# Two transformer layers with attention, routed experts and quantized linear blocks

A Trainium2 kernel in raw Bass, and a series of changes to it. Each change is traced through the code, then its result is given.

The kernel holds eight batches of 512 rows in `x_all` and takes each through a first layer of sixteen causal heads and a routed feed-forward of `UNITS` units. A second part then works in two passes of four batches: three blocks of linear maps with dequantized, low-rank-corrected weights, followed by attention with four query heads and two key heads. TensorE projects, transposes and scores into eight PSUM banks; ScalarE makes copies, rounded high parts and exponentials; VectorE makes remainders, statistics, row maxima and residual sums; Pool makes masks, inverse square roots and the softmax divisions. The sync engine issues the loads, spreads row sums and expert weights through DRAM, and stores the finished rows. Each engine runs its own instruction stream, and explicit semaphore counts order the streams against each other.

## The inputs

The reference program's inputs, by name, type and shape:

~~~text
L0_attn_x: float32 [8, 512, 128]
L0_attn_Q: float32 [64, 128, 16]
L0_attn_K: float32 [64, 128, 16]
L0_attn_V: float32 [64, 128, 16]
L0_attn_W: float32 [128, 64, 16]
L0_ffn_router_weight: float32 [32, 128]
L0_ffn_e_score_bias: float32 [32]
L0_ffn_gate_up_proj: float32 [32, 128, 128]
L0_ffn_down_proj: float32 [32, 128, 64]
L0_ffn_shared_gate_w: float32 [128, 128]
L0_ffn_shared_up_w: float32 [128, 128]
L0_ffn_shared_down_w: float32 [128, 128]
L1_attn_norm_w: float32 [128]
L1_attn_Wq: float32 [128, 128]
L1_attn_Wk: float32 [128, 64]
L1_attn_Wv: float32 [128, 64]
L1_attn_Wo: float32 [128, 128]
L1_attn_gate: float32 []
L1_attn_log_temperature: float32 []
L1_ffn_qweights: int32 [6, 128, 128]
L1_ffn_scales: float32 [6, 128, 8]
L1_ffn_biases: float32 [6, 128]
L1_ffn_lora_a: float32 [6, 32, 128]
L1_ffn_lora_b: float32 [6, 128, 32]
L1_ffn_ln_gamma: float32 [3, 128]
L1_ffn_ln_beta: float32 [3, 128]
~~~

## The kernel

This version passes the check below. Parts that the changes do not touch are left out, as marked.

~~~python
from contextlib import ExitStack
import concourse.bass as bass
from concourse import mybir
F32 = mybir.dt.float32
F32R = mybir.dt.float32r
BF16 = mybir.dt.bfloat16
I32 = mybir.dt.int32
U32 = mybir.dt.uint32
ACT = mybir.ActivationFunctionType
ALU = mybir.AluOpType
AX = mybir.AxisListType.X
P = 128
B, T, D = 8, 512, 128
TILES = T // P
H0, DQ = 16, 64
PAIRS = H0 // 2
E, I, TOPK = 32, 64, 6
UNITS = 1 + E // 2
H1, KV1, HD1 = 4, 2, 32
QKV1 = (H1 + 2 * KV1) * HD1
R, GROUP, NLIN = 32, 16, 6
BLOCKS = NLIN // 2
EPS = 1e-5
EPS_RMS = 1e-6
EPS_L2 = 1e-12
NORM_MIN = 1e-12
NEG = -1e30
GONE = -3e38
TAKEN = 3e38
SCALE0 = (DQ / D) / DQ
OUT0 = 1.0 / H0
G = 4
ROUNDS0 = B * PAIRS
TT = B * TILES
LNS = 1 + BLOCKS
STEPS = BLOCKS * G
CHUNKS = [[3], [2, 0], [1]]
NCH = len(CHUNKS)
SCORE_BANK = [0, 2, 0]
SCORE_COL = {3: 0, 2: 0, 0: 384, 1: 0}
TURNS = 5
VHALVES = H0 * DQ // 512
FILLS = TILES * VHALVES
RROWS = 4
CROWS = 3
ROUNDS1 = B * 2
PROB = {3: 0, 2: 512, 0: 896, 1: 1024}
HALF = 1280
# ... lines 49 to 53 left out
class Chain:
    def __init__(self, eng, sem, base):
        self.eng, self.sem, self.base, self.n = eng, sem, base, 0
    def step(self, ins):
        ins.then_inc(self.sem, 1)
        self.n += 1
        self.eng.wait_ge(self.sem, self.base + self.n)
        return self
def build(nc, a, out_dram):
    with ExitStack() as ctx:
        def sb(name, shape, dt=F32):
            return ctx.enter_context(nc.sbuf_tensor(name, shape, dt))
        def sem(name):
            return ctx.enter_context(nc.semaphore(name))
        x_all = sb("x_all", [P, B, TILES, D])
        v_all = sb("v_all", [P, TILES, H0 * DQ])
        with ExitStack() as first:
            wqkv_hi = first.enter_context(nc.sbuf_tensor("wqkv_hi", [P, 3, PAIRS, P], F32R))
            with ExitStack() as raw:
                wqkv_raw = raw.enter_context(nc.sbuf_tensor("wqkv_raw", [P, 3, PAIRS, P], F32))
            wqkv_lo = first.enter_context(nc.sbuf_tensor("wqkv_lo", [P, 3, PAIRS, P], F32R))
# ... lines 75 to 97 left out
        hide1 = sb("hide1", [P, HD1], BF16)
        mhalf = sb("mhalf", [P, TT])
        stats = sb("stats", [P, TT, 6])
        mv = sb("mv", [P, TT, 2])
        var = sb("var", [P, TT])
        rstd = sb("rstd", [P, TT])
        xn = sb("xn", [P, TILES, D])
        spread = xn
# ... lines 106 to 113 left out
        probs = sb("probs", [P, 2 * HALF])
        rrow = sb("rrow", [P, RROWS, T])
        pt = sb("pt", [P, 2, TILES, TILES, P])
        yt = sb("yt", [P, PAIRS, T])
        rl, rexp, comb = (sb(n, [P, TILES, E]) for n in ("rl", "rexp", "comb"))
        comb_et = rexp[:, :, :].rearrange("p t e -> p (t e)").rearrange("p (e t) -> p t e", t=TILES)
        combt = comb[:, :, :].rearrange("p t e -> p (t e)")
        rinv0_rows = rl[0:PAIRS * 2 * TILES, :, :].rearrange("p t e -> p (t e)")
        corr, left = (sb(n, [P, TILES, E + 2]) for n in ("corr", "left"))
        route_sum = sb("route_sum", [P, 2, TILES])
        crow = sb("crow", [P, CROWS, T])
        sg = sb("sg", [P, 2, T])
        hm = sb("hm", [P, 2, T])
        rsmall = sb("rsmall", [P, 2, TT])
        top8 = sb("top8", [P, TILES, 8])
        table_out = sb("table_out", [P, 1])
        nmean = sb("nmean", [P, TT])
        nmr = sb("nmr", [P, TT])
        ss1 = sb("ss1", [P, G, TILES * (H1 + KV1)])
        rn1 = sb("rn1", [P, G, TILES * (H1 + KV1)])
        with ExitStack() as first:
            gu_hi = first.enter_context(nc.sbuf_tensor("gu_hi", [P, UNITS, 2 * P], F32R))
            with ExitStack() as raw:
                gu_raw = raw.enter_context(nc.sbuf_tensor("gu_raw", [P, UNITS, 2 * P], F32))
            gu_lo = first.enter_context(nc.sbuf_tensor("gu_lo", [P, UNITS, 2 * P], F32R))
        room0 = sb("room0", [P, UNITS * 2 * P])
        room1 = sb("room1", [P, UNITS * 2 * P])
        mv_b = mv[:, :, :].rearrange("p (b t) s -> p b t s", t=TILES)
        rstd_b = rstd[:, :].rearrange("p (b t) -> p b t", t=TILES)
        flat_pt = pt[:, :, :, :, :].rearrange("p h j t q -> p (h j t q)")
        flat_yt = yt[:, :, :].rearrange("p n t -> p (n t)")
        qw = probs[:, 0:NLIN * D].rearrange("p (n d) -> p n d", n=NLIN).bitcast(I32)
        qs, bias_raw = (probs[:, k * NLIN * D:(k + 1) * NLIN * D].rearrange("p (n d) -> p n d", n=NLIN) for k in (1, 2))
        la, lb = (flat_pt[0:R, k * NLIN * D:(k + 1) * NLIN * D].rearrange("p (n d) -> p n d", n=NLIN) for k in (0, 1))
        lora = flat_pt[:, 2 * NLIN * D:3 * NLIN * D]
        room = [v_all[:, :, :].rearrange("p t n -> p (t n)"), room0[:, :], room1[:, :], flat_yt]
        def rows(v):
            return v.rearrange("p (t n) -> p t n", t=TILES)
# ... lines 152 to 158 left out
        QK = (H1 + KV1) * HD1
        sq1 = [rows(room[g][:, 6 * T:6 * T + TILES * QK]) for g in range(G)]
        psum = ctx.enter_context(nc.psum_tensor("psum", [P, 8, 512], F32))
        bank = [psum[:, i, :] for i in range(8)]
        TURN_BANK = [4, 5, 4, 5, 4]
        SUMS = bank[5]
        ACC = bank[7]
        UNIT_BANKS = [bank[0:2], bank[2:4]]
        def qk_banks(n):
            return (bank[4], bank[5]) if n < ROUNDS0 and n % PAIRS == 0 else (bank[6], bank[7])
        def rows1_bank(g):
            return bank[4] if g == G - 1 else bank[7]
        x_loaded = [sem(f"x_loaded{i}") for i in range(B)]
        wqkv_loaded = [sem(f"wqkv_loaded{i}") for i in range(3)]
        router_loaded = sem("router_loaded")
        gu_loaded = sem("gu_loaded")
        w1_room = sem("w1_room")
        w1_loaded = sem("w1_loaded")
        w1_taken = sem("w1_taken")
        w_loaded = sem("w_loaded")
        ident_ready = sem("ident_ready")
        mask_ready = sem("mask_ready")
        pool_setup = sem("pool_setup")
        wqkv_hi_ready = sem("wqkv_hi_ready")
        wqkv_lo_ready = sem("wqkv_lo_ready")
        rw_hi_ready = sem("rw_hi_ready")
        rw_lo_ready = sem("rw_lo_ready")
        gu_hi_ready = sem("gu_hi_ready")
        gu_lo_ready = sem("gu_lo_ready")
        act_setup = sem("act_setup")
        lora_done = sem("lora_done")
        lora_taken = sem("lora_taken")
        lin_ready = sem("lin_ready")
        dve_chain = sem("dve_chain")
        var_ready = sem("var_ready")
# ... lines 194 to 236 left out
        rows_done = sem("rows_done")
        rows_ready = sem("rows_ready")
        x1_var_ready = sem("x1_var_ready")
        x1_rstd_ready = sem("x1_rstd_ready")
# ... lines 241 to 253 left out
        h_ready = sem("h_ready")
        ffn_done = sem("ffn_done")
        ffn_ready = sem("ffn_ready")
        stored = sem("stored")
        sums = nc.dram_tensor("sums", (B, PAIRS, 2, TILES * P), F32).ap()
        weights = nc.dram_tensor("weights", (B, E, TILES * P), F32).ap()
        def max_count(n, c):
            return n * NCH + ([1, 2, 3] if n < ROUNDS0 and n % PAIRS == 0 else [1, 3, 2])[c]
        exp_count = max_count
        def turn_count(n, s):
            return n * TURNS + [1, 2, 5, 4, 3][s]
        def turned_rows(n):
            return pt1 if n >= ROUNDS0 and n % 2 else pt
        block = ctx.enter_context(nc.Block())
        x_v = a["x"].rearrange("b (t p) d -> b p t d", p=P)
        out_v = out_dram.rearrange("b (t p) d -> b p t d", p=P)
        GROUPS = B // G
        NORM_AFTER, STATS1_AFTER, ROWS_AFTER, LOGITS_AFTER, QK_AFTER, V_AFTER = 1, 3, 5, 7, 9, 12
        SUMS_AFTER = 6
        LORA_AFTER = 11
        GU_PIECES = [slice(0, 5), slice(5, 9), slice(9, 13), slice(13, UNITS)]
        WQKV_PIECES = [(slice(0, 2), slice(0, 1)), (slice(2, 3), slice(0, PAIRS)), (slice(0, 2), slice(1, PAIRS))]
        late_loads = [
            (down[:, :, :], a["down"]), (w_out0[:, :, :], a["w_out0"]),
            (wqkv1[:, :], a["wqkv1"]), (norm_w[:, :], a["norm_w"]), (wo1[:, :], a["wo1"]),
            (gate1[:, :], a["gate1"].partition_broadcast(P)), (temp1[:, 0:1], a["temp1"].partition_broadcast(P)),
            (bias_col[:, :], a["bias_col"]), (ln_g[:, :], a["ln_g"]), (ln_b[:, :], a["ln_b"]),
        ]
        W_LOADS = 16 * len(late_loads)
        w1_loads = [(qw, a["qw"]), (la, a["la"]), (lb, a["lb"]), (bias_raw, a["bias_row"].partition_broadcast(P))]
        w1_loads += [(qs[g * GROUP:(g + 1) * GROUP, :, :], a["qs"][g, :, :].partition_broadcast(GROUP)) for g in range(D // GROUP)]
        W1_LOADS = 16 * len(w1_loads)
        @block.sync
        def _(sp):
            def load_x(b):
                sp.dma_start(x_all[:, b, :, :], x_v[b, :, :, :]).then_inc(x_loaded[b], 16)
            wqkv_v = a["wqkv"].rearrange("p (a b n) -> p a b n", a=3, n=P)
            load_x(0)
            for i, (ab, pairs) in enumerate(WQKV_PIECES):
                sp.dma_start(wqkv_raw[:, ab, pairs, :], wqkv_v[:, ab, pairs, :]).then_inc(wqkv_loaded[i], 16)
                if i == 0:
                    sp.dma_start(rw_raw[:, :], a["router"]).then_inc(router_loaded, 16)
                    sp.dma_start(ebias[:, :], a["ebias"].partition_broadcast(P)).then_inc(router_loaded, 16)
            sp.dma_start(gu_raw[:, :, :], a["gu"]).then_inc(gu_loaded, 16)
            for dst, src in late_loads:
                sp.dma_start(dst, src).then_inc(w_loaded, 16)
            for b in range(1, B):
                load_x(b)
            def store_weights(b):
                sp.wait_ge(combt_ready, b + 1)
                sp.dma_start(weights[b, :, :].rearrange("e (t q) -> (e t) q", q=P), combt).then_inc(combt_stored, 16)
                sp.wait_ge(combt_stored, 16 * (b + 1))
            def spread_weights(b, u):
                m = b * (UNITS - 1) + u - 1
                if m >= CROWS:
                    sp.wait_ge(hm_ready, m - CROWS + 1)
                for h in range(2):
                    sp.dma_start(crow[h * I:(h + 1) * I, m % CROWS, :],
                                 weights[b, 2 * (u - 1) + h, :].partition_broadcast(I)).then_inc(crow_loaded[m % CROWS], 16)
            def store_sums(b):
                sp.wait_ge(rinv0_copied, b + 1)
                sp.dma_start(sums[b, :, :, :].rearrange("p h (t q) -> (p h t) q", q=P), rinv0_rows).then_inc(rinv0_stored, 16)
            def spread_sums0(b, p):
                n = b * PAIRS + p
                if n >= RROWS:
                    sp.wait_ge(y_divided, n - RROWS + 1)
                for h in range(2):
                    sp.dma_start(rrow[h * DQ:(h + 1) * DQ, p % RROWS, :], sums[b, p, h, :].partition_broadcast(DQ)).then_inc(rrow0_loaded[p % RROWS], 16)
            for b in range(B):
                store_weights(b)
                for u in range(1, 1 + CROWS):
                    spread_weights(b, u)
                store_sums(b)
                spread_weights(b, 1 + CROWS)
                sp.wait_ge(rinv0_stored, 16 * (b + 1))
                for p in range(RROWS):
                    spread_sums0(b, p)
                for u in range(2, UNITS):
                    if u + CROWS < UNITS:
                        spread_weights(b, u + CROWS)
                    if RROWS <= u - SUMS_AFTER + RROWS < PAIRS:
                        spread_sums0(b, u - SUMS_AFTER + RROWS)
                    if b == 0:
                        sp.wait_ge(y_done, PAIRS)
                        for dst, src in w1_loads[2 * (u - 2):2 * (u - 1)]:
                            sp.dma_start(dst, src).then_inc(w1_loaded, 16)
            for b in range(B):
                sp.wait_ge(rows_ready, b + 1)
                sp.dma_start(out_v[b, :, :, :], x_all[:, b, :, :]).then_inc(stored, 16)
            sp.wait_ge(stored, 16 * B)
        @block.gpsimd
        def _(pool):
            setup = Chain(pool, pool_setup, 0)
            pool.memset(mhalf[:, :], -0.5).then_inc(pool_setup, 1)
            setup.n += 1
            setup.step(pool.memset(ident[:, :], 0.0))
            pool.affine_select(out=ident[:, :], in_=ident[:, :], compare_op=ALU.not_equal, fill=1.0, base=0,
                               pattern=[[-1, P]], channel_multiplier=1).then_inc(ident_ready, 1)
            def inv_sqrt0(b):
                s = slice(b * TILES, (b + 1) * TILES)
                pool.wait_ge(var_ready, b + 1)
                pool.tensor_tensor(rstd[:, s], var[:, s], mhalf[:, s], ALU.pow).then_inc(rstd_ready, 1)
            def causal_pieces(later, hide, k):
                for h in range(P // k):
                    rows_h = slice(h * k, (h + 1) * k)
                    setup.step(pool.affine_select(out=later[rows_h, :, :], in_=later[rows_h, :, :], compare_op=ALU.is_ge, fill=1.0,
                                                  base=0, pattern=[[-k, P // k], [1, P]], channel_multiplier=-1))
                    setup.step(pool.affine_select(out=hide[rows_h, :], in_=hide[rows_h, :], compare_op=ALU.not_equal, fill=NEG,
                                                  base=0, pattern=[[-1, k]], channel_multiplier=1))
            setup.step(pool.memset(later0[:, :, :], 0.0))
            setup.step(pool.memset(hide0[:, :], 0.0))
            inv_sqrt0(0)
            causal_pieces(later0, hide0, DQ)
            pool.memset(corr[:, :, E:E + 2], GONE).then_inc(mask_ready, 1)
            def spread_sums1(n):
                pool.wait_ge(rinv_ready, ROUNDS0 + 2 * n + 2)
                if n:
                    pool.wait_ge(sums_turned, n)
                heads = rinv1[:, :].rearrange("p (h t) -> p t h", h=H1)
                pool.tensor_copy(spread[:, :, :].rearrange("p t (h m) -> p t h m", h=H1),
                                 heads.unsqueeze(3).to_broadcast([P, TILES, H1, HD1])).then_inc(spread_ready, 1)
            def divide_batch(b):
                for p in range(PAIRS):
                    n = b * PAIRS + p
                    pool.wait_ge(rrow0_loaded[n % RROWS], 32 * (n // RROWS + 1))
                    pool.wait_ge(y_ready, n + 1)
                    pool.tensor_tensor(yt[:, p, :], yt[:, p, :], rrow[:, p % RROWS, :], ALU.mult).then_inc(y_divided, 1)
            def split_gu(k):
                u = GU_PIECES[k]
                pool.wait_ge(gu_hi_ready, k + 1)
                pool.tensor_tensor(gu_lo[:, u, :], gu_raw[:, u, :], gu_hi[:, u, :].bitcast(F32), ALU.subtract).then_inc(gu_lo_ready, 1)
            for k in range(len(GU_PIECES)):
                split_gu(k)
            def second_layer_weights():
                setup.step(pool.memset(bias_on[:, :], 0.0))
                for part in range(3):
                    setup.step(pool.memset(bias_on[32 * part:32 * part + 1, :], 1.0))
                setup.step(pool.memset(later1[:, :, :], 0.0))
                setup.step(pool.memset(hide1[:, :], 0.0))
                causal_pieces(later1, hide1, HD1)
                pool.wait_ge(w1_loaded, W1_LOADS)
                for part in range(3):
                    rest = slice(32 * part, 32 * part + 32) if part else slice(0, P)
                    for k in range(part):
                        if k:
                            setup.step(pool.tensor_copy(bias_bf[rest, :, :], bias_raw[rest, :, :]))
                        setup.step(pool.tensor_tensor(bias_raw[rest, :, :], bias_raw[rest, :, :], bias_bf[rest, :, :], ALU.subtract))
                    setup.step(pool.tensor_copy(bias_bf[rest, :, :], bias_raw[rest, :, :]))
                setup.step(pool.tensor_copy(lin[:, :, :], qw))
                setup.step(pool.tensor_scalar(lin[:, :, :], lin[:, :, :], 1.0 / 7.5, -1.0, ALU.mult, ALU.add))
                setup.step(pool.tensor_tensor(lin[:, :, :], lin[:, :, :], qs, ALU.mult))
                pool.wait_ge(lora_taken, 2)
                pool.tensor_tensor(lin[:, :, :].rearrange("p i o -> p (i o)"), lin[:, :, :].rearrange("p i o -> p (i o)"), lora,
                                   ALU.add).then_inc(lin_ready, 1)
            def inv_sqrt1(b):
                s = slice(b * TILES, (b + 1) * TILES)
                pool.wait_ge(x1_var_ready, b + 1)
                setup.step(pool.tensor_tensor(rstd[:, s], var[:, s], mhalf[:, s], ALU.pow))
                pool.tensor_tensor(nmr[:, s], nmean[:, s], rstd[:, s], ALU.mult)
                setup.step(pool.tensor_tensor(rsmall[:, 1, s], rstd[:, s], rstd[:, s], ALU.mult))
                setup.step(pool.tensor_tensor(rsmall[:, 1, s], rsmall[:, 1, s], mv[:, s, 1], ALU.mult))
                setup.step(pool.tensor_scalar(rsmall[:, 1, s], rsmall[:, 1, s], EPS_RMS, None, ALU.add))
                pool.tensor_tensor(rsmall[:, 0, s], rsmall[:, 1, s], mhalf[:, s], ALU.pow).then_inc(x1_rstd_ready, 1)
            for b in range(B):
                if b < B - 1:
                    inv_sqrt0(b + 1)
                divide_batch(b)
                if b == 0:
                    second_layer_weights()
                else:
                    inv_sqrt1(b - 1)
            inv_sqrt1(B - 1)
            for q in range(GROUPS):
                n0 = q * G
                def inv_sqrt(k, g):
                    s = slice((n0 + g) * TILES, (n0 + g + 1) * TILES)
                    pool.wait_ge(var1_ready, (q * BLOCKS + k) * G + g + 1)
                    setup.step(pool.tensor_tensor(rstd[:, s], var[:, s], mhalf[:, s], ALU.pow))
                    pool.tensor_tensor(nmr[:, s], nmean[:, s], rstd[:, s], ALU.mult).then_inc(nmr_ready, 1)
                def add_rows1(g):
                    pool.wait_ge(tr1_done[g], q + 1)
                    pool.tensor_tensor(xn1[g], xn1[g], x_all[:, n0 + g, :, :], ALU.add).then_inc(xr_ready[g], 1)
                def inv_norms(g, half):
                    c = slice(half * TILES // 2 * (H1 + KV1), (half + 1) * TILES // 2 * (H1 + KV1))
                    pool.wait_ge(ss1_ready, n0 + g + 1)
                    pool.tensor_tensor(rn1[:, g, c], ss1[:, g, c], mhalf[:, 0:TILES // 2 * (H1 + KV1)], ALU.pow).then_inc(rn1_ready, 1)
                def norm_qk(g):
                    pool.wait_ge(rn1_ready, 2 * (n0 + g) + 2)
                    rn = rn1[:, g, :].rearrange("p (t h) -> p t h", t=TILES)
                    setup.step(pool.tensor_tensor(rn[:, :, 0:H1], rn[:, :, 0:H1], temp1[:, 1:2].unsqueeze(1).to_broadcast([P, TILES, H1]), ALU.mult))
# ... lines 444 to 465 left out
                inv_sqrt(1, 3)
                inv_norms(1, 0)
                inv_sqrt(2, 0)
                inv_sqrt(2, 1)
                inv_norms(1, 1)
                inv_sqrt(2, 2)
                inv_sqrt(2, 3)
                norm_qk(1)
                for g in range(2, G):
                    inv_norms(g, 0)
                    inv_norms(g, 1)
                    norm_qk(g)
                for g in range(G):
                    spread_sums1(n0 + g)
                    pool.wait_ge(rrow_ready, n0 + g + 1)
                    pool.wait_ge(y_ready, ROUNDS0 + n0 + g + 1)
                    pool.tensor_tensor(y1t[g], y1t[g], rrow[:, 0, :], ALU.mult).then_inc(y_divided, 1)
        @block.scalar
        def _(act):
            def load_table(func):
                act.activation(table_out[:, :], mhalf[:, 0:1], func)
            act.wait_ge(pool_setup, 1)
            load_table(ACT.Exp)
            for i, (ab, pairs) in enumerate(WQKV_PIECES):
                act.wait_ge(wqkv_loaded[i], 16)
                act.activation(wqkv_hi[:, ab, pairs, :], wqkv_raw[:, ab, pairs, :], ACT.Copy).then_inc(wqkv_hi_ready, 1)
                if i == 0:
                    act.wait_ge(router_loaded, 32)
                    act.activation(rw_hi[:, :], rw_raw[:, :], ACT.Copy).then_inc(rw_hi_ready, 1)
                    act.wait_ge(tr_done, 1)
                    act.activation(xt_hi[:, 0, :], bank[4], ACT.Copy).then_inc(xt_hi_ready, 1)
            def split_gu(k):
                u = GU_PIECES[k]
                act.wait_ge(gu_loaded, 16)
                act.activation(gu_hi[:, u, :], gu_raw[:, u, :], ACT.Copy).then_inc(gu_hi_ready, 1)
            def second_layer_weights():
                act.wait_ge(w_loaded, W_LOADS)
                act.activation(wqkv1[:, :], wqkv1[:, :], ACT.Copy, scale=norm_w[:, 0:1])
                act.activation(wo1[:, :], wo1[:, :], ACT.Copy, scale=gate1[:, 0:1]).then_inc(act_setup, 1)
                act.wait_ge(lora_done, 1)
                act.activation(lora[:, 0:512], bank[4], ACT.Copy).then_inc(lora_taken, 1)
                act.activation(lora[:, 512:NLIN * D], bank[5][:, 0:NLIN * D - 512], ACT.Copy).then_inc(lora_taken, 1)
            def router_exps(b):
                act.wait_ge(rl_ready, b + 1)
                act.activation(rexp[:, :, :], rl[:, :, :], ACT.Exp).then_inc(rexp_done, 1)
            def copy_xt(b):
                act.wait_ge(tr_done, b + 1)
                act.activation(xt_hi[:, b % 2, :], bank[4], ACT.Copy).then_inc(xt_hi_ready, 1)
# ... lines 514 to 526 left out
            def round_q(n, scale):
                act.wait_ge(qk_done, n * 2 + 1)
                act.activation(qk_hi[:, n % 2, 0, :], qk_banks(n)[0], ACT.Copy, scale=scale).then_inc(qk_hi_ready, 1)
            def round_k(n):
                act.wait_ge(qk_done, n * 2 + 2)
                act.activation(qk_hi[:, n % 2, 1, :], qk_banks(n)[1], ACT.Copy).then_inc(qk_hi_ready, 1)
            def take_tile1(rnd):
                act.wait_ge(turned, turn_count(rnd, 4))
                act.activation(turned_rows(rnd)[:, :, 0:2, 1, :], bank[TURN_BANK[4]].rearrange("p (h j q) -> p h j q", h=2, q=P), ACT.Copy).then_inc(pt4_ready, 1)
            def take_sums1(n):
                act.wait_ge(sums_turned, n + 1)
                act.wait_ge(y_divided, ROUNDS0 + n)
                act.activation(rrow[:, 0, :], SUMS, ACT.Copy).then_inc(rrow_ready, 1)
            def take_sums0(b):
                act.wait_ge(rinv0_turned, b + 1)
                act.activation(rinv0_rows, SUMS[0:PAIRS * 2 * TILES, 0:P], ACT.Copy).then_inc(rinv0_copied, 1)
            def copy_y(n):
                act.wait_ge(y_done, n + 1)
                act.activation(yt[:, n % PAIRS, :], bank[6], ACT.Copy).then_inc(y_ready, 1)
# ... lines 546 to 550 left out
            def copy_combt(b):
                act.wait_ge(combt_done, b + 1)
                act.activation(combt, bank[7][:, 0:P], ACT.Copy).then_inc(combt_ready, 1)
            def first_layer(b):
# ... lines 555 to 558 left out
                for p in range(PAIRS):
# ... lines 560 to 569 left out
                    if p < PAIRS - 1:
                        round_k(n + 1)
                    else:
                        copy_combt(b)
                    exps(n, 2)
# ... lines 575 to 601 left out
            def norm_rows1(n0, g):
                act.wait_ge(x1_rstd_ready, n0 + g + 1)
                for t in range(TILES):
                    k = (n0 + g) * TILES + t
                    last = act.activation(xn1[g][:, t, :], x_all[:, n0 + g, t, :], ACT.Identity, scale=rstd[:, k:k + 1], bias=nmr[:, k:k + 1])
                last.then_inc(row1_ready[g], 1)
            round_q(0, SCALE0)
# ... lines 609 to 616 left out
            for q in range(GROUPS):
                n0 = q * G
                def take_ht(g):
                    act.wait_ge(tr1_done[g], q + 1)
                    act.activation(ht[g], bank[g], ACT.Copy).then_inc(ht_ready[g], 1)
# ... lines 622 to 635 left out
                def gelu(k, g):
                    act.wait_ge(znt_done, (q * BLOCKS + k) * G + g + 1)
                    act.activation(gt[g], bank[4 + g % 2], ACT.Gelu, scale=ln_g[:, k:k + 1], bias=ln_b[:, k:k + 1]).then_inc(gt_ready, 1)
# ... lines 639 to 673 left out
                def copy_y1(g):
                    act.wait_ge(y_done, ROUNDS0 + n0 + g + 1)
                    act.activation(y1t[g], bank[6], ACT.Copy).then_inc(y_ready, 1)
                for r in range(2 * G + 1):
# ... lines 678 to 689 left out
                        exps(n, 2)
                    if first and g:
                        take_sums1(n0 + g - 1)
                        copy_y1(g - 1)
                    if r < 2 * G:
                        exps(n, 1)
                    if q + 1 < GROUPS and r >= 2 * G - 1:
                        act.wait_ge(rows_ready, n0 + r - 2 * G + 2)
                        norm_rows1(n0 + G, r - 2 * G + 1)
                if q + 1 < GROUPS:
                    act.wait_ge(rows_ready, n0 + G - 1)
                    norm_rows1(n0 + G, G - 2)
                load_table(ACT.Gelu)
        @block.vector
        def _(dve):
            chain = Chain(dve, dve_chain, 0)
            def stats0(b):
                dve.wait_ge(x_loaded[b], 16)
                for t in range(TILES):
                    last = dve.bn_stats(stats[:, b * TILES + t, :], x_all[:, b, t, :])
                chain.step(last)
            def variances0(b):
                s = slice(b * TILES, (b + 1) * TILES)
                for t in range(TILES):
                    last = dve.bn_aggr(mv[:, b * TILES + t, :], stats[:, b * TILES + t, :])
                chain.step(last)
                dve.tensor_scalar(var[:, s], mv[:, s, 1], EPS, None, ALU.add).then_inc(var_ready, 1)
            def norm_rows(b, dst):
                dve.wait_ge(rstd_ready, b + 1)
                for t in range(TILES):
                    last = dve.tensor_scalar(dst[:, t, :], x_all[:, b, t, :], mv_b[:, b, t, 0:1], rstd_b[:, b, t:t + 1],
                                             ALU.subtract, ALU.mult)
                last.then_inc(row_ready, 1)
            def split_xt(b):
                dve.wait_ge(xt_hi_ready, b + 1)
                dve.tensor_tensor(xt_lo[:, b % 2, :], bank[4], xt_hi[:, b % 2, :].bitcast(F32), ALU.subtract).then_inc(xt_lo_ready, 1)
# ... lines 726 to 730 left out
            def over_experts(v):
                return v.unsqueeze(2).to_broadcast([P, TILES, E])
# ... lines 733 to 757 left out
            def route_weights(b):
# ... lines 759 to 762 left out
                chain.step(dve.tensor_reduce(sm, comb[:, :, :], AX, ALU.add))
                chain.step(dve.tensor_scalar(sm, sm, NORM_MIN, None, ALU.max))
            def route_divide():
                chain.step(dve.reciprocal(ri, sm))
                dve.tensor_tensor(comb_et, comb[:, :, :], over_experts(ri), ALU.mult).then_inc(comb_ready, 1)
# ... lines 768 to 782 left out
            def rest_q(n, scale):
                dve.wait_ge(qk_hi_ready, n * 2 + 1)
                dve.scalar_tensor_tensor(qk_lo[:, n % 2, 0, :], qk_banks(n)[0], scale, qk_hi[:, n % 2, 0, :].bitcast(F32),
                                         ALU.mult, ALU.subtract).then_inc(qk_lo_ready, 1)
            def rest_k(n):
                dve.wait_ge(qk_hi_ready, n * 2 + 2)
                dve.tensor_tensor(qk_lo[:, n % 2, 1, :], qk_banks(n)[1], qk_hi[:, n % 2, 1, :].bitcast(F32), ALU.subtract).then_inc(qk_lo_ready, 1)
            def take_turned(rnd, steps):
                for s in steps:
                    dve.wait_ge(turned, turn_count(rnd, s))
                    dve.tensor_copy(turned_rows(rnd)[:, s % 2, :, 3 - s // 2, :], bank[TURN_BANK[s]].rearrange("p (j q) -> p j q", q=P)).then_inc(pt_ready, 1)
            mneg_h = mneg[:, :].rearrange("p (h t) -> p h t", h=2)
            def row_maxima(rnd, c):
                dve.wait_ge(scored, rnd * NCH + c + 1)
                for t in CHUNKS[c]:
                    b, o = SCORE_BANK[c], SCORE_COL[t]
                    last = dve.tensor_reduce(mneg_h[:, :, t], psum[:, b:b + 2, o:o + P * (t + 1)], AX, ALU.max, negate=True)
                last.then_inc(max_ready, 1)
# ... lines 801 to 821 left out
            def gate(n, u):
                dve.wait_ge(silu_done, n + 1)
                last = dve.tensor_tensor((sg if u else hm)[:, u % 2, :], sg[:, u % 2, :], UNIT_BANKS[u % 2][1], ALU.mult)
                last.then_inc(su_done, 1)
            def hidden(b, u):
# ... lines 827 to 832 left out
            def add_rows(b):
                dve.wait_ge(acc_done, b + 1)
                x = x_all[:, b, :, :].rearrange("p t d -> p (t d)")
                dve.tensor_tensor(x, x, ACC, ALU.add).then_inc(x1_ready, 1)
            def end_of_batch(b):
                if b:
                    add_rows(b - 1)
            def first_layer(b):
                for p in range(PAIRS):
                    n = b * PAIRS + p
                    if p == 0:
# ... lines 844 to 848 left out
                        rest_k(n + 1)
                    else:
                        take_turned(n - 1, range(0, 2))
                        row_maxima(n, 0)
# ... lines 853 to 864 left out
                for u in range(UNITS):
# ... lines 866 to 873 left out
                    if b and u == STATS1_AFTER:
                        row_stats(b - 1, x_all[:, b - 1, :, :], x1_var_ready)
                    if b < B - 1:
                        if u == ROWS_AFTER:
# ... lines 878 to 883 left out
            def row_stats(b, src, out_sem):
# ... lines 885 to 890 left out
                chain.step(last)
                dve.tensor_scalar(nmean[:, s], mv[:, s, 0], -1.0, None, ALU.mult)
                dve.tensor_scalar(var[:, s], mv[:, s, 1], EPS, None, ALU.add).then_inc(out_sem, 1)
            def norm_rows1(n0, g):
                dve.wait_ge(x1_rstd_ready, n0 + g + 1)
                for t in range(TILES):
                    k = (n0 + g) * TILES + t
                    last = dve.tensor_scalar(xn1[g][:, t, :], x_all[:, n0 + g, t, :], mv[:, k, 0:1], rstd[:, k:k + 1], ALU.subtract, ALU.mult)
                last.then_inc(row1_ready[g], 1)
            for b in range(B):
# ... lines 901 to 904 left out
            dve.wait_ge(x1_ready, B)
            row_stats(B - 1, x_all[:, B - 1, :, :], x1_var_ready)
            for q in range(GROUPS):
                n0 = q * G
                def stats1(k, g):
                    dve.wait_ge(lin_done, (q * BLOCKS + k) * G + g + 1)
                    row_stats(n0 + g, rows(bank[g]), var1_ready)
                def square_qk(g):
                    dve.wait_ge(qkv1_ready, n0 + g + 1)
                    chain.step(dve.tensor_tensor(sq1[g], qkv1[g][:, :, 0:QK], qkv1[g][:, :, 0:QK], ALU.mult))
                    chain.step(dve.tensor_reduce(ss1[:, g, :].rearrange("p (t h) -> p t h", t=TILES), sq1[g].rearrange("p t (h d) -> p t h d", d=HD1), AX, ALU.add))
                    dve.tensor_scalar(ss1[:, g, :], ss1[:, g, :], EPS_L2 * EPS_L2, None, ALU.max).then_inc(ss1_ready, 1)
                def add_hidden(k, g):
                    dve.wait_ge(f_done, (q * (BLOCKS - 1) + k) * G + g + 1)
                    dve.scalar_tensor_tensor(ht[g], bank[g], bias_col[:, 2 * k + 1:2 * k + 2], ht[g], ALU.add, ALU.add).then_inc(h_ready, 1)
                def take_ffn(g):
                    dve.wait_ge(ffn_done, n0 + g + 1)
                    dve.wait_ge(xr_ready[g], q + 1)
                    x = xn1[g].rearrange("p t d -> p (t d)")
                    dve.tensor_tensor(x, x, bank[g], ALU.add).then_inc(ffn_ready, 1)
# ... lines 925 to 927 left out
                if q:
                    last_rows()
                    dve.wait_ge(rows_ready, n0)
                    norm_rows1(n0, G - 1)
                stats1(0, 1)
# ... lines 933 to 944 left out
                stats1(1, 3)
                add_hidden(1, 0)
                add_hidden(1, 1)
                stats1(2, 0)
                rest_q(ROUNDS0 + n0, 1.0)
                stats1(2, 1)
                add_hidden(1, 2)
                rest_k(ROUNDS0 + n0)
                add_hidden(1, 3)
                stats1(2, 2)
                stats1(2, 3)
                square_qk(3)
                take_ffn(0)
                take_ffn(1)
                row_maxima(ROUNDS0 + n0 * 2, 0)
                take_ffn(2)
                take_ffn(3)
                def add_attention(g, n0=n0):
                    dve.wait_ge(rows_done, n0 + g + 1)
                    dve.tensor_tensor(x_all[:, n0 + g, :, :].rearrange("p t d -> p (t d)"), rows1_bank(g), xn1[g].rearrange("p t d -> p (t d)"),
                                      ALU.add).then_inc(rows_ready, 1)
                for r in range(2 * G + 1):
                    n, g, first = ROUNDS0 + n0 * 2 + r, r // 2, r % 2 == 0
                    if first and g > 1:
                        add_attention(g - 2)
                    if r:
                        take_turned(n - 1, range(0, 2))
                    if 0 < r < 2 * G:
                        row_maxima(n, 0)
                    if r:
                        invert_sums(n - 1)
                    if first and g + 1 < G:
                        rest_q(ROUNDS0 + n0 + g + 1, 1.0)
                    if r:
                        take_turned(n - 1, [3, 2])
# ... lines 980 to 983 left out
                    if r < 2 * G:
                        row_maxima(n, 1)
                def last_rows(add=add_attention):
                    add(G - 1)
                if q == GROUPS - 1:
                    last_rows()
        @block.tensor
        def _(pe):
            mm = nc.tensor.matmul
            K = dict(skip_group_check=True)
# ... lines 994 to 1009 left out
            def project_values(b, fills):
                for f in fills:
                    t, half = f // VHALVES, f % VHALVES
                    if f >= 2:
                        pe.wait_ge(v_taken, b * FILLS + f - 1)
                    else:
                        pe.wait_ge(qk_lo_ready, b * PAIRS * 2 + f + 1)
                        if b == 1:
# ... lines 1018 to 1037 left out
            def turn_step(rnd, s):
# ... lines 1039 to 1047 left out
                if s == 3:
                    pe.wait_ge(pt_ready, rnd * (TURNS - 1) + 2)
                blocks = [(s % 2, 3, j) for j in range(4)] if s < 2 else [(s % 2, 2, j) for j in range(3)] + [(s % 2, 0, 0)]
                if s == 4:
                    blocks = [(h, 1, j) for h in range(2) for j in range(2)]
# ... lines 1053 to 1078 left out
            def weigh_pair(n):
                p = n % PAIRS
                weigh_values(bank[6], n, [(pt[:, h, :, :, :], lambda k, c=p * P + h * DQ: v_all[:, k, c:c + DQ]) for h in range(2)], DQ)
            def project_unit(b, u):
                n = b * UNITS + u
                if u >= 2:
                    pe.wait_ge(su_done, n - 1)
                else:
                    pe.wait_ge(exp_done, exp_count((b + 1) * PAIRS - 1, 2 - u))
                for i in range(2):
# ... lines 1089 to 1091 left out
            def unit_down(b, u):
                if u:
                    pe.wait_ge(hm_ready, b * (UNITS - 1) + u)
                else:
                    pe.wait_ge(su_done, b * UNITS + 1)
                    pe.wait_ge(combt_ready, b + 1)
# ... lines 1098 to 1106 left out
            def first_rows(b):
                pe.wait_ge(row_ready, b + 1)
                transpose_rows(bank[4], xn).then_inc(tr_done, 1)
# ... lines 1110 to 1119 left out
            def turn_weights(b):
                pe.wait_ge(comb_ready, b + 1)
                nc.tensor.transpose(bank[7][:, 0:P], rexp[:, :, :].rearrange("p t e -> p (t e)"), ident[:, :]).then_inc(combt_done, 1)
            def score0(n, c):
                score_chunk(n, c, n % 2, ROWS0, later0, hide0)
# ... lines 1125 to 1130 left out
            def slot(n, head):
# ... lines 1132 to 1144 left out
                if p < PAIRS - 1:
                    pe.wait_ge(y_ready, n - 1) if p > 1 else pe.wait_ge(qk_lo_ready, n * 2 + 1)
                    project_qk(n + 1, [0])
                pe.wait_ge(qk_lo_ready, n * 2 + 2)
# ... lines 1149 to 1151 left out
                if p < PAIRS - 1:
                    project_qk(n + 1, [1])
                else:
                    turn_weights(n // PAIRS)
                turn_step(n - 1, 3)
# ... lines 1157 to 1159 left out
                score0(n, 2)
                pe.wait_ge(qk_lo_ready, (n + 1) * 2 + 1) if p < PAIRS - 1 else pe.wait_ge(y_ready, n - 1)
                weigh_pair(n - 1)
            def first_head(b):
# ... lines 1164 to 1233 left out
            for q in range(GROUPS):
                n0 = q * G
                def turn_q(g):
                    pe.wait_ge(qkn_ready, n0 + g + 1)
                    transpose_rows(bank[6], qkv1[g][:, :, 0:H1 * HD1]).then_inc(qk_done, 1)
                def turn_k(g):
                    transpose_rows(bank[7], kn1[g]).then_inc(qk_done, 1)
# ... lines 1241 to 1244 left out
                def turn_rows(g):
                    pe.wait_ge(row1_ready[g], q + 1)
                    transpose_rows(bank[g], xn1[g]).then_inc(tr1_done[g], 1)
# ... lines 1248 to 1258 left out
                def lin_in(k, g):
                    if k:
                        pe.wait_ge(h_ready, (q * (BLOCKS - 1) + k - 1) * G + g + 1)
                    else:
                        pe.wait_ge(ht_ready[g], q + 1)
                    mm(bank[g], bias_on[0:96, :], bias_bf[0:96, 2 * k, :].unsqueeze(1).to_broadcast([96, TILES, D]), start=True, stop=False, **K)
# ... lines 1265 to 1267 left out
                def turn_norm(k, g):
# ... lines 1269 to 1273 left out
                    elif q:
                        pe.wait_ge(rows_ready, n0)
                    transpose_rows(bank[4 + g % 2], zn[g]).then_inc(znt_done, 1)
                def lin_out(k, g):
# ... lines 1278 to 1341 left out
                def last_rows(out=output_rows):
                    out(G - 1)
                def score1(r, c):
                    head_rows = [slice((2 * (r % 2) + h) * HD1, (2 * (r % 2) + h + 1) * HD1) for h in range(2)]
                    score_chunk(ROUNDS0 + n0 * 2 + r, c, (n0 + r // 2) % 2, head_rows, later1, hide1)
# ... lines 1347 to 1352 left out
                for r in range(2 * G + 1):
# ... lines 1354 to 1366 left out
                    if first and 0 < g < G - 1:
                        if g > 1:
                            pe.wait_ge(rows_ready, n0 + g - 1)
                        turn_k(g + 1)
                    if r:
# ... lines 1372 to 1391 left out
def kernel(**inputs):
# ... lines 1393 to 1397 left out
    def heads_first(w):
        return w.transpose(1, 2, 0).reshape(D, H0 * DQ)
# ... lines 1400 to 1428 left out
    for name, v in lay.items():
        v = _np.ascontiguousarray(v)
        arrays[f"in_{name}"] = v
        args[name] = nc.dram_tensor(f"in_{name}", v.shape, _mybir.dt.from_np(v.dtype), kind="ExternalInput").ap()
    out = nc.dram_tensor("out_rows", (B, T, D), F32, kind="ExternalOutput").ap()
# ... lines 1434 to 1437 left out
~~~

## The check

Each version is built for the chip and then run in the instruction-level simulator with its race detector on. The run must end, and the outputs must be finite and agree with the reference within bounds. A version can fail by a data race (a PSUM bank conflict among them), a semaphore race, a deadlock, NaN or inf, wrong values, a read of memory that it has not written, or a refusal by the build. The simulator fills memory that was never written with NaN and refuses most reads of bytes that still belong to an earlier tile.

## Change 1, to the kernel above

~~~diff
--- before.py
+++ after.py
@@ -128,6 +128,7 @@
         top8 = sb("top8", [P, TILES, 8])
         table_out = sb("table_out", [P, 1])
         nmean = sb("nmean", [P, TT])
+        row_of = sb("row_of", [P, TT], I32)
         nmr = sb("nmr", [P, TT])
         ss1 = sb("ss1", [P, G, TILES * (H1 + KV1)])
         rn1 = sb("rn1", [P, G, TILES * (H1 + KV1)])
@@ -173,6 +174,8 @@
         router_loaded = sem("router_loaded")
         gu_loaded = sem("gu_loaded")
         w1_room = sem("w1_room")
+        rows_listed = sem("rows_listed")
+        scattered = sem("scattered")
         w1_loaded = sem("w1_loaded")
         w1_taken = sem("w1_taken")
         w_loaded = sem("w_loaded")
@@ -268,6 +271,7 @@
         x_v = a["x"].rearrange("b (t p) d -> b p t d", p=P)
         out_v = out_dram.rearrange("b (t p) d -> b p t d", p=P)
         GROUPS = B // G
+        GATHERED = 3
         NORM_AFTER, STATS1_AFTER, ROWS_AFTER, LOGITS_AFTER, QK_AFTER, V_AFTER = 1, 3, 5, 7, 9, 12
         SUMS_AFTER = 6
         LORA_AFTER = 11
@@ -297,8 +301,13 @@
             sp.dma_start(gu_raw[:, :, :], a["gu"]).then_inc(gu_loaded, 16)
             for dst, src in late_loads:
                 sp.dma_start(dst, src).then_inc(w_loaded, 16)
-            for b in range(1, B):
-                load_x(b)
+            sp.wait_ge(rows_listed, 1)
+            x_flat = a["x"].rearrange("b (t p) d -> (b t) p d", p=P)
+            for b in range(GATHERED + 1, B):
+                for t in range(TILES):
+                    k = b * TILES + t
+                    r = sp.value_load(row_of[0:1, k:k + 1], min_val=0, max_val=B * T - P)
+                    sp.dma_start(x_all[:, b, t, :], a["x"].rearrange("b t d -> (b t) d")[bass.ds(r, P), :]).then_inc(x_loaded[b], 16)
             def store_weights(b):
                 sp.wait_ge(combt_ready, b + 1)
                 sp.dma_start(weights[b, :, :].rearrange("e (t q) -> (e t) q", q=P), combt).then_inc(combt_stored, 16)
@@ -338,9 +347,11 @@
                         for dst, src in w1_loads[2 * (u - 2):2 * (u - 1)]:
                             sp.dma_start(dst, src).then_inc(w1_loaded, 16)
             for b in range(B):
-                sp.wait_ge(rows_ready, b + 1)
-                sp.dma_start(out_v[b, :, :, :], x_all[:, b, :, :]).then_inc(stored, 16)
-            sp.wait_ge(stored, 16 * B)
+                if b % 2:
+                    sp.wait_ge(rows_ready, b + 1)
+                    sp.dma_start(out_v[b, :, :, :], x_all[:, b, :, :]).then_inc(stored, 16)
+            sp.wait_ge(stored, 16 * B // 2)
+            sp.wait_ge(scattered, 16 * TILES * B // 2)
         @block.gpsimd
         def _(pool):
             setup = Chain(pool, pool_setup, 0)
@@ -365,6 +376,7 @@
             inv_sqrt0(0)
             causal_pieces(later0, hide0, DQ)
             pool.memset(corr[:, :, E:E + 2], GONE).then_inc(mask_ready, 1)
+            pool.iota(row_of[:, :], [[P, TT]], base=0, channel_multiplier=1).then_inc(rows_listed, 1)
             def spread_sums1(n):
                 pool.wait_ge(rinv_ready, ROUNDS0 + 2 * n + 2)
                 if n:
@@ -382,6 +394,14 @@
                 u = GU_PIECES[k]
                 pool.wait_ge(gu_hi_ready, k + 1)
                 pool.tensor_tensor(gu_lo[:, u, :], gu_raw[:, u, :], gu_hi[:, u, :].bitcast(F32), ALU.subtract).then_inc(gu_lo_ready, 1)
+            pool.wait_ge(rows_listed, 1)
+            for b in range(1, GATHERED + 1):
+                for t in range(TILES):
+                    k = b * TILES + t
+                    pool.indirect_dma_start(x_all[:, b, t, :], None, a["x"].rearrange("b t d -> (b t) d"),
+                                            bass.IndirectOffsetOnAxis(row_of[:, k:k + 1], 0)).then_inc(x_loaded[b], 16)
+            for b in range(1, GATHERED + 1):
+                pool.wait_ge(x_loaded[b], 16 * TILES)
             for k in range(len(GU_PIECES)):
                 split_gu(k)
             def second_layer_weights():
@@ -423,6 +443,13 @@
                 else:
                     inv_sqrt1(b - 1)
             inv_sqrt1(B - 1)
+            def store_rows(b):
+                pool.wait_ge(rows_ready, b + 1)
+                for t in range(TILES):
+                    k = b * TILES + t
+                    pool.indirect_dma_start(out_dram.rearrange("b t d -> (b t) d"), bass.IndirectOffsetOnAxis(row_of[:, k:k + 1], 0),
+                                            x_all[:, b, t, :], None).then_inc(scattered, 16)
+                pool.wait_ge(scattered, 16 * (b // 2 + 1) * TILES)
             for q in range(GROUPS):
                 n0 = q * G
                 def inv_sqrt(k, g):
@@ -480,6 +507,10 @@
                     pool.wait_ge(rrow_ready, n0 + g + 1)
                     pool.wait_ge(y_ready, ROUNDS0 + n0 + g + 1)
                     pool.tensor_tensor(y1t[g], y1t[g], rrow[:, 0, :], ALU.mult).then_inc(y_divided, 1)
+                    if g == 1:
+                        store_rows(n0)
+                    if g == 3:
+                        store_rows(n0 + 2)
         @block.scalar
         def _(act):
             def load_table(func):
@@ -704,7 +735,7 @@
         def _(dve):
             chain = Chain(dve, dve_chain, 0)
             def stats0(b):
-                dve.wait_ge(x_loaded[b], 16)
+                dve.wait_ge(x_loaded[b], 16 * TILES if b else 16)
                 for t in range(TILES):
                     last = dve.bn_stats(stats[:, b * TILES + t, :], x_all[:, b, t, :])
                 chain.step(last)
~~~

The change builds an index tile row_of, loads batches 1 to 3 by indirect DMA and later ones tile by tile at register offsets, and stores even batches by indirect scatter. Two things are to be checked: whether the rows_ready count awaited in store_rows is reachable without later Pool instructions, and whether every x_loaded[b] wait covers all transfers into that batch of x_all.

`store_rows(n0)` waits for `rows_ready` at n0 + 1 and `store_rows(n0 + 2)` for n0 + 3. VectorE posts these counts in `add_attention(0)` at r = 4 and `add_attention(2)` at r = 8, each ahead of `invert_sums(n - 1)` in the same trip. Earlier on Pool, `spread_sums1` at g = 1 and g = 3 waits for `rinv_ready` at the fourth and eighth round of the pass, so both posts lie behind Pool already. Four scatters for each of four even batches bring `scattered` to the 256 that sync awaits.

Batch 0 keeps one load and a wait for 16. Batches 1 to 3 get four indirect loads and batches 4 to 7 four register-offset loads, 16 each, so `16 * TILES` is the whole sum and stands for all four tiles. Pool waits for 64 on batches 1 to 3 before `split_gu`.

`row_of[p, k]` is 128k + p, at most 3968 in row 0, which equals `B * T - P`. Both issuers wait for `rows_listed`, and Pool reaches that iota with batch 0 alone.

Verdict: it passes the check.

Result: the version passed the check.

## Change 2, to the kernel above

~~~diff
--- before.py
+++ after.py
@@ -959,7 +959,7 @@
                 row_maxima(ROUNDS0 + n0 * 2, 0)
                 take_ffn(2)
                 take_ffn(3)
-                def add_attention(g, n0=n0):
+                def add_attention(g):
                     dve.wait_ge(rows_done, n0 + g + 1)
                     dve.tensor_tensor(x_all[:, n0 + g, :, :].rearrange("p t d -> p (t d)"), rows1_bank(g), xn1[g].rearrange("p t d -> p (t d)"),
                                       ALU.add).then_inc(rows_ready, 1)
~~~

The change removes the default argument n0=n0 from add_attention, so the function reads n0 from the enclosing scope when it is called. Two things are to be checked: whether add_attention called from inside the r loop addresses its own group's rows of x_all, and whether n0 still belongs to the group being finished when last_rows runs in the next pass over q.

Inside the r loop `add_attention(g - 2)` is called at r = 4, 6 and 8, with g - 2 equal to 0, 1 and 2. At those calls `n0` is that of the running pass, so batches 0 to 2 and then 4 to 6 are addressed correctly.

Batch G - 1 is left to `last_rows`, whose default `add=add_attention` keeps the function but not the value of `n0`. The first pass's `last_rows` is called in the second pass, after `n0 = q * G` has set `n0` to 4. It should finish batch 3 on `rows_done` at 4. It emits a wait for 4 + 3 + 1 = 8 and addresses `x_all[:, 7]`.

The eighth count belongs to batch 7. VectorE stands on it ahead of `norm_rows1(n0, G - 1)`, which alone brings `row1_ready[3]` to 2, since ScalarE's calls cover g = 0, 1 and 2. TensorE's `turn_rows(3)` waits for that 2 before batch 7 can be turned, so `rows_done` never reaches 8. VectorE waits for TensorE and TensorE for VectorE: a deadlock.

Verdict: it deadlocks.

Result: the version deadlocked.

~~~text
DeadlockException: Deadlock detected!
simulate(): machine quiescent with 55 timeline(s) still parked — deadlock:
  core 0 I-1265: parked on SemWait { wait: SyncWait { sync_type: semaphore, id: 206, ant_name: Some("var1_ready"), wait_mode: sem_ge_imm, wait_value: Some(14), wait_reg: None }, receive_overhead_ns: 35 }
  core 0 I-1267: parked on DeviceAcquire { device: Engine { engine: Pool, component: WAIT_STAGE }, role: OTHER, parts: DeviceParts { mask: 65535, mode: 0 } }
  core 0 I-1269: parked on DeviceAcquire { device: Engine { engine: Pool, component: WAIT_STAGE }, role: OTHER, parts: DeviceParts { mask: 65535, mode: 0 } }
  core 0 I-1271: parked on DeviceAcquire { device: Engine { engine: Pool, component: WAIT_STAGE }, role: OTHER, parts: DeviceParts { mask: 65535, mode: 0 } }
[cut]
~~~

## Change 3, on top of change 1

~~~diff
--- before.py
+++ after.py
@@ -507,10 +507,6 @@
                     pool.wait_ge(rrow_ready, n0 + g + 1)
                     pool.wait_ge(y_ready, ROUNDS0 + n0 + g + 1)
                     pool.tensor_tensor(y1t[g], y1t[g], rrow[:, 0, :], ALU.mult).then_inc(y_divided, 1)
-                    if g == 1:
-                        store_rows(n0)
-                    if g == 3:
-                        store_rows(n0 + 2)
         @block.scalar
         def _(act):
             def load_table(func):
@@ -735,7 +731,7 @@
         def _(dve):
             chain = Chain(dve, dve_chain, 0)
             def stats0(b):
-                dve.wait_ge(x_loaded[b], 16 * TILES if b else 16)
+                dve.wait_ge(x_loaded[b], 16)
                 for t in range(TILES):
                     last = dve.bn_stats(stats[:, b * TILES + t, :], x_all[:, b, t, :])
                 chain.step(last)
~~~

The change drops both calls of store_rows from the Pool loop and makes stats0 wait for 16 on x_loaded[b] for every batch. Two things are to be checked: whether x_loaded[b] at 16 means that all four tiles of x_all that stats0 reads have landed, and whether scattered reaches the count that the sync engine awaits at the end.

In the version it starts from, batches 1 to 3 are filled by four indirect loads each and batches 4 to 7 by four register-offset loads. Every load adds 16 to the same `x_loaded[b]`, so its final count is 64. `stats0(b)` now waits for 16 once and then reads `x_all[:, b, t, :]` for all four t. The Trainium skill (DMA: Bandwidth & Descriptors) states that transfers in flight on one semaphore fill each other's counts, so 16 does not even name one finished tile. For batch 1 the wait can pass after the first load's increment or any later one, up to the last, and the statistics may read tiles that have not landed. Pool's own wait for 64 holds back Pool, not VectorE. Batch 0, with a single load, is safe.

`scattered` is incremented only in `store_rows`, which nothing calls any more, while sync awaits `16 * TILES * B // 2` = 256. That second fault would leave sync waiting at 0. It is sync's last instruction, so the semaphore race at `x_loaded[1]` is met first.

Verdict: it fails with a semaphore race.

Result: the version failed with a semaphore race.

~~~text
SemaphoreRace: DVE (I-4210) waits for semaphore $101 x_loaded1 >= 16, which can be met by Pool (I-983) (incremented it to 16) and also by Pool (I-992) (incremented it to 64): on hardware the wait may pass after either.
~~~
